# A change to a kernel

A Trainium2 kernel in raw Bass. Each change is traced through the code before it is run; then its result is given, and at the end why.

## The inputs

From the reference program:

~~~python
kernel_name = 'mk_sandwich_d1_jaxref_r8_119b2f'
~~~

The reference program's inputs, by name, type and shape:

~~~text
L0_attn_x_bld: float32 [4, 1024, 128]
L0_attn_Wq: float32 [128, 16, 64]
L0_attn_Wkv_down: float32 [128, 32]
L0_attn_Wk_up: float32 [32, 16, 64]
L0_attn_Wv_up: float32 [32, 16, 64]
L0_attn_Wout: float32 [16, 64, 128]
L0_ffn_ln1_g: float32 [128]
L0_ffn_ln1_b: float32 [128]
L0_ffn_Wqkv: float32 [128, 384]
L0_ffn_Wproj: float32 [128, 128]
L0_ffn_ln2_g: float32 [128]
L0_ffn_ln2_b: float32 [128]
L0_ffn_Wgate: float32 [128, 8]
L0_ffn_W1: float32 [8, 128, 512]
L0_ffn_b1: float32 [8, 512]
L0_ffn_W2: float32 [8, 512, 128]
L0_ffn_b2: float32 [8, 128]
~~~

## The kernel

This version passes the check below. Parts that the changes do not touch are left out, as marked.

~~~python
from contextlib import ExitStack
import concourse.bass as bass
from concourse import mybir
F32 = mybir.dt.float32
F32R = mybir.dt.float32r
BF16 = mybir.dt.bfloat16
U32 = mybir.dt.uint32
ALU = mybir.AluOpType
ACT = mybir.ActivationFunctionType
AX = mybir.AxisListType
P = 128
BANK = 512
BATCH, SEQ, DIM = 4, 1024, 128
TOK = BATCH * SEQ
BLOCKS = TOK // P
SB = SEQ // P
CHUNKS = SEQ // BANK
CB = BANK // P
HEADS, LATENT, KDIM = 16, 32, 64
GROUP = 4
GROUPS = HEADS // GROUP
# ... lines 22 to 24 left out
EXPERTS, HIDDEN, TOPK = 8, 512, 2
CAPACITY = 2 * TOK // EXPERTS
EPS = 1e-5
MASKED = -2.0 ** 126
STACK = 96
ROWS = STACK + 2
RING = 4
UNITS = 12 * GROUP
M_ITEMS = 24
M_PASS = 4 * (M_ITEMS + 2) + 2
class Tally:
    def __init__(self, sem, start=0, per=0):
        self.sem, self.start, self.per = sem, start, per
        self.base, self.n = start, 0
    def turn(self, i):
        self.base, self.n = self.start + i * self.per, 0
    def next(self, k=1):
        self.n += k
        return self.base + self.n
def key_blocks(c):
    return [(kb, max(0, kb - CB * c) * P) for kb in range(CB * (c + 1))]
def max_items():
# ... lines 47 to 88 stand in the diff
        self.scores_ready = sem(f"{name}_scores_ready")
# ... lines 90 to 97 stand in the diff
def build(nc, t, dump=None):
    with ExitStack() as ctx:
        tensors = {}
        def sb(name, shape, dt=F32, scope=ctx):
            tensors[name] = scope.enter_context(nc.sbuf_tensor(name, shape, dt))
            return tensors[name]
        def sem(name):
            return ctx.enter_context(nc.semaphore(name))
        tile_ps = ctx.enter_context(nc.psum_tensor("tile_ps", [P, 2, 2 * BANK], F32))
        score_ps = ctx.enter_context(nc.psum_tensor("score_ps", [P, 2, BANK], F32))
# ... lines 108 to 119 stand in the diff
        mean_var = sb("mean_var", [P, BLOCKS, 2])
        var_eps = sb("var_eps", [P, BLOCKS])
# ... lines 122 to 124 left out
        both = ctx.enter_context(ExitStack())
        q_stack = sb("q_stack", [P, RING, GROUP, SEQ], F32R, both)
# ... lines 127 to 133 stand in the diff
            xn_t = sb("xn_t", [P, TOK], F32, first)
            k_stack1 = sb("k_stack1", [P, RING, SEQ], F32R, first)
            v_blocks1 = sb("v_blocks1", [P, RING, SB, LATENT], F32, first)
# ... lines 137 to 140 left out
            attended = sb("attended", [P, GROUPS, SEQ], F32, first)
            down3 = sb("down3", [P, 3, LATENT], F32, first)
            absorbed_q = sb("absorbed_q", [P, HEADS * LATENT], F32, first)
            absorbed_o = sb("absorbed_o", [P, GROUPS, DIM], F32, first)
# ... lines 145 to 152 left out
        with ExitStack() as between:
# ... lines 154 to 159 left out
            qk_high = sb("qk_high", [P, 2, SEQ], F32R, between)
            qk_low = sb("qk_low", [P, 2, SEQ], F32R, between)
        k_stack2 = sb("k_stack2", [P, RING, GROUP, SEQ], F32R, second)
# ... lines 163 to 168 stand in the diff
        h2_t = sb("h2_t", [P, 2, SEQ], F32, last_part)
        ROUTE = [P, BLOCKS, EXPERTS]
# ... lines 171 to 204 left out
        w_loaded, consts, ones_rows = sem("w_loaded"), sem("consts"), sem("ones_rows")
# ... lines 206 to 209 left out
        a1 = Layer("a1", KDIM ** -0.5, True, LATENT, 3 * GROUP + 2, sem)
        a2 = Layer("a2", HD2 ** -0.5, False, HD2 + 1, 9, sem)
        a1.k_stack, a1.v_blocks = k_stack1, v_blocks1
# ... lines 213 to 225 stand in the diff
        h2_ready, logits_ready = sem("h2_ready"), sem("logits_ready")
        exp_in, exp_out, mask_ready, count_ready = sem("exp_in"), sem("exp_out"), sem("mask_ready"), sem("count_ready")
# ... lines 228 to 236 left out
        def passes(eng, do):
            with eng.Fori(0, BATCH - 1) as i:
                do(i, False)
            do(BATCH - 1, True)
# ... lines 241 to 263 stand in the diff
                for k in range(TOPK):
                    pool.indirect_dma_start(
# ... lines 266 to 276 left out
        def _(sp):
            for b in range(BATCH):
                sp.dma_start(x[:, blocks_of(b), :], tokens(t["x"], b)).then_inc(x_in[b], 16)
                if b == 0:
                    sp.dma_start(wq_raw, t["wq"].rearrange("d h k -> d (h k)")).then_inc(w_loaded, 16)
                    sp.dma_start(wk_raw, t["wk"].rearrange("c h k -> c (h k)")).then_inc(w_loaded, 16)
                    sp.dma_start(wv_raw, t["wv"].rearrange("c h k -> c (h k)")).then_inc(w_loaded, 16)
# ... lines 284 to 291 stand in the diff
                    sp.dma_start(q_stack[STACK + part:STACK + part + 1, r, :, :].bitcast(F32)
                                 .rearrange("p h (n q) -> p (h n) q", q=P),
                                 max_rows[n * part:n * (part + 1), :].bitcast(F32)).then_inc(a.max_in[r], 16)
            def slots_of(a, stack_in):
                tile_done = Tally(a.tile_done, 2, a.pass_tiles)
                for g in range(2):
                    if a.queries:
                        sp.wait_ge(a.tile_done, tile_done.next())
                    stack_in(g, 0)
                sp.wait_ge(a.tile_done, tile_done.next(M_ITEMS + 1))
                max_rows_in(a, 0)
# ... lines 303 to 320 stand in the diff
                for j in range(GROUP):
                    rows = slice(LATENT * j, LATENT * (j + 1))
                    for part, src in enumerate((q_high, q_high, q_low)):
                        sp.dma_start(q_stack[LATENT * part:LATENT * (part + 1), g, j, :].bitcast(F32),
                                     src[rows, :].bitcast(F32)).then_inc(done, 16)
# ... lines 326 to 328 left out
            def stack_in2(g, b):
                done = a2.stack_in[g]
                sp.wait_ge(qk_stored, 16 * 4 * BATCH)
                heads = slice(GROUP * g, GROUP * (g + 1))
# ... lines 333 to 345 left out
            for b in range(BATCH):
                sp.wait_ge(x1_ready, SB * (b + 1))
                sp.dma_start(tokens(x1_dram, b), x[:, blocks_of(b), :]).then_inc(x1_stored, 16)
                for w, dram in enumerate((q_dram, k_dram)):
                    sp.wait_ge(mid_dve, 2 * b + w + 1)
                    for low, src in enumerate((qk_high, qk_low)):
# ... lines 352 to 363 stand in the diff
                sp.dma_start(slots_in[CAPACITY * e:CAPACITY * (e + 1), :].rearrange("(p n) d -> p (n d)", p=P),
                             zeros[:]).then_inc(zeroed, 16)
# ... lines 366 to 395 left out
        def _(act):
# ... lines 397 to 402 left out
            def copy(out, src):
                return act.activation(out, src, ACT.Copy)
# ... lines 405 to 418 left out
            for j in range(GROUP):
                rows, col = slice(LATENT * j, LATENT * (j + 1)), BANK * (j % 2)
# ... lines 421 to 425 left out
            for b in range(BATCH):
                act.wait_ge(pre_ready, n + 1)
                copy(latent[0:STACK, SEQ * b:SEQ * (b + 1)], tile_ps[0:STACK, n % 2, :]).then_inc(high_written, 1)
                n += 1
            drain(latent_rows[:].rearrange("p n c -> p (n c)"), tile_ps[:, n % 2, :])
# ... lines 431 to 452 stand in the diff
                for _ in range(3):
                    square_root(b)
                act.wait_ge(mid_ready, 7 * b + 1)
                copy(h_t[:, b % 2, :], tile_ps[:, (7 * b) % 2, :]).then_inc(mid_act, 1)
# ... lines 457 to 482 left out
            for e in range(EXPERTS):
                act.wait_ge(w_in2[e % 2], 48 * (e // 2 + 1))
                for c in range(2):
                    for f in range(HIDDEN // P):
                        unit = 8 * e + 4 * c + f
# ... lines 488 to 491 left out
                                       bias=b1[:, e, f:f + 1]).then_inc(hid_done, 1)
            for b in range(BATCH):
# ... lines 494 to 501 stand in the diff
            for w, raw in enumerate((wk_raw, wv_raw)):
                for g in range(8):
                    at = (8 * w + g) * LATENT
# ... lines 505 to 507 left out
            for h in range(HEADS):
                k = slice(KDIM * (h % 2), KDIM * (h % 2 + 1))
                col = BANK * (h % 2) + LATENT * (h // 2)
# ... lines 511 to 528 left out
            for b in range(BATCH):
                pe.wait_ge(pre_done, n - 1)
                for c in range(CHUNKS):
                    at = SEQ * b + BANK * c
# ... lines 533 to 542 left out
            def attention(a):
                pe.sem_inc(a.quad_done, 2)
# ... lines 545 to 550 stand in the diff
                    pe.wait_ge(a.tile_done, tile_done.next())
                    tiles += 1
                    return tile_ps[:, (tiles - 1) % 2, :]
                def keys_of(r, h):
                    return a.k_stack[0:ROWS, r, :] if a.queries else a.k_stack[0:ROWS, r, h, :]
                def queries(g, b):
# ... lines 557 to 560 left out
                    last.then_inc(a.tile_ready, 1)
                def max_scores(r, heads, qb):
                    tile = next_tile()
                    keys = (qb + 1) * P
                    for at, h in enumerate(heads):
# ... lines 566 to 575 stand in the diff
                    tile = next_tile()
                    pe.transpose(tile[:, 0:P], max_parts[:].rearrange("p a b -> p (a b)").bitcast(F32),
                                 ident[:]).then_inc(a.tile_ready, 1)
                def score(r, c, kb, off, h, unit):
                    pe.wait_ge(a.probs_ready, probs_ready.next())
# ... lines 581 to 595 stand in the diff
                                         probs[:, (GROUP * quad + h) % 8, off:],
                                         start=kb == 0, stop=True, skip_group_check=True)
                    return last
                def sums(kb, off, quad):
                    for h in range(GROUP):
                        last = pe.matmul(sum_ps[LATENT * h:LATENT * (h + 1), off:], ones[:, 0:LATENT],
                                         probs[:, (GROUP * quad + h) % 8, off:],
                                         start=kb == 0, stop=True, skip_group_check=True)
                    return last
                def turn(drained):
                    pe.wait_ge(a.chunk_free, drained)
                    tile = next_tile()
# ... lines 608 to 613 stand in the diff
                pe.wait_ge(a.stack_in[0], 16 * a.q_dmas)
                for heads, qb in max_items():
                    max_scores(0, heads, qb)
# ... lines 617 to 657 stand in the diff
            pe.wait_ge(a1.tile_done, 2 + A1_TILES)
# ... lines 659 to 666 left out
            for b in range(BATCH):
# ... lines 668 to 682 left out
                for w in range(2):
                    tile = mid_tile(b, 5 + w)
                    for m in range(SB):
# ... lines 686 to 693 stand in the diff
                    pb, pk = divmod(3 * b + k - 2, 3)
# ... lines 695 to 763 left out
        def _(dve):
# ... lines 765 to 789 left out
            def norm_apply(out, src, b, signal=None):
                for n in range(SB * b, SB * (b + 1)):
                    ins = dve.tensor_scalar(out[:, n, :], src[:, n, :], mean_var[:, n, 0:1], rstd[:, n:n + 1],
                                            ALU.subtract, ALU.mult)
                    if signal is not None:
# ... lines 795 to 811 stand in the diff
                norm_apply(xn, x, b, normed)
            for b in range(BATCH):
                dve.wait_ge(high_written, b + 1)
                rows = slice(LATENT, 2 * LATENT)
                dve.tensor_tensor(latent[rows, SEQ * b:SEQ * (b + 1)], tile_ps[rows, (8 + b) % 2, :],
                                  latent[rows, SEQ * b:SEQ * (b + 1)].bitcast(F32), ALU.subtract).then_inc(pre_done, 1)
# ... lines 818 to 829 stand in the diff
                    nonlocal tiles
                    dve.wait_ge(a.tile_ready, tile_ready.next())
                    tile_done.next()
                    tiles += 1
                    return tile_ps[:, (tiles - 1) % 2, :]
                def queries(last_use):
# ... lines 836 to 838 left out
                    dve.tensor_copy(q_high[:], tile).then_inc(a.high_ready, 1)
                    dve.wait_ge(a.high_ready, high_ready.next())
                    dve.tensor_tensor(q_low[:], tile, q_high[:].bitcast(F32), ALU.subtract).then_inc(a.tile_done, 1)
# ... lines 842 to 875 stand in the diff
                    dve.reciprocal(turn_inv[:], tile[:, :, :, HD2:HD2 + 1]).then_inc(a.inverse_ready, 1)
                    dve.wait_ge(a.inverse_ready, inverse_ready.next())
                    out = x[:, bass.ds(i * SB + CB * c, CB), P // GROUP * g:P // GROUP * (g + 1)]
                    for m in range(CB):
# ... lines 880 to 885 stand in the diff
                for heads, qb in max_items():
                    max_scores(heads, qb)
                max_to_rows(None)
                tile_ready.start += a.first_tiles
# ... lines 890 to 913 stand in the diff
            dve.wait_ge(a1.tile_done, 2 + A1_TILES)
            dve.memset(v_tokens[:], 1.0).then_inc(v_ones, 1)
            for b in range(BATCH):
                norm_stats(xn, b)
                norm_apply(xn, xn, b)
                part = blocks_of(b)
                dve.tensor_tensor(x[:, part, :], x[:, part, :], xn[:, part, :], ALU.add).then_inc(x1_ready, SB)
                dve.wait_ge(x1_ready, SB * (b + 1))
                norm_stats(x, b)
                norm_apply(xn, x, b)
# ... lines 924 to 930 stand in the diff
                shape = [P, SB, 2 * HEADS, HD2 // 2]
                cos, sin = (rope[:, k, :, :].unsqueeze(2).broadcast_to(shape) for k in range(2))
# ... lines 933 to 942 left out
                if b:
                    dve.wait_ge(qk_stored, 16 * 4 * b)
                for w in range(2):
                    dve.wait_ge(qk_rounded, 2 * b + w + 1)
# ... lines 947 to 961 stand in the diff
            link(ins)
            for b in range(BATCH):
                part = blocks_of(b)
                dve.wait_ge(post_ready, 3 * b + 2)
                tile = tile_ps[:, (3 * b + 1) % 2, :].rearrange("p (n o) -> p n o", o=DIM)
                dve.tensor_tensor(xn[:, part, :], tile, xn[:, part, :], ALU.add).then_inc(post_dve, 1)
# ... lines 968 to 974 stand in the diff
            dve.wait_ge(logits_ready, 1)
            logits = value_ps[:, 0:BLOCKS * EXPERTS].rearrange("p (n e) -> p n e", e=EXPERTS)
            link(dve.tensor_reduce(row_value[:], logits, AX.X, ALU.max))
            dve.tensor_tensor(r0, logits, wide(row_value[:]), ALU.subtract).then_inc(exp_in, 1)
# ... lines 979 to 1069 left out
~~~

## The check

Each version is built for the chip and then run in the instruction-level simulator with its race detector on. The run must end, and the outputs must be finite and agree with the reference within bounds. A version can fail by a data race, a semaphore race, a deadlock, NaN or inf, wrong values, a read of memory that it has not written, or a refusal by the build. The simulator fills memory that was never written with NaN and refuses most reads of bytes that still belong to an earlier tile.

## Change 1, to the kernel above

~~~diff
--- before.py
+++ after.py
@@ -47,42 +47,56 @@
     short = [((h, h + 1), qb) for qb in range(CB) for h in (0, 2)]
     long = [((h,), qb) for qb in range(CB, SB) for h in range(GROUP)]
     return short + long
-def slot_steps(next_max, sums, turns):
+def pass_steps(layer, last):
     quads = [(c, kb, off) for c in range(CHUNKS) for kb, off in key_blocks(c)]
-    steps, items, done = [], max_items() if next_max else [], 0
-    places = 2 * (len(quads) - 1)
-    for n, quad in enumerate(quads):
-        for h in range(GROUP):
-            steps.append(("score", (quad, h), n))
-            if n and h == 0:
-                steps.append(("values", quads[n - 1], n - 1))
-                if not sums and quads[n - 1][0] != quad[0]:
-                    steps.append(("normalise", quads[n - 1][0], None))
-            if n and h == 2 and sums:
-                steps.append(("sums", quads[n - 1], n - 1))
-                if quads[n - 1][0] != quad[0]:
-                    steps.append(("normalise", quads[n - 1][0], None))
-            if n > 1 and h == 3 and turns and quads[n - 2][0] != quads[n - 1][0]:
-                steps.append(("turn", quads[n - 2][0], None))
-            if h % 2:
-                place = 2 * n + h // 2 + 1
-                want = min(len(items), -(-place * len(items) // places))
-                steps += [("max", item, None) for item in items[done:want]]
-                done = want
-                if next_max and place == places:
-                    steps.append(("max rows", None, None))
-    steps.append(("values", quads[-1], len(quads) - 1))
-    if sums:
-        steps.append(("sums", quads[-1], len(quads) - 1))
-    steps.append(("normalise", CHUNKS - 1, None))
-    if turns:
-        steps.append(("turn", CHUNKS - 1, None))
+    steps, after = [], []
+    def finish(g, c):
+        if layer.sums:
+            return [(g, "inverse", (c, m), None) for m in range(CB)] + [(g, "scale", c, None)]
+        return [(g, "turn", c, None)]
+    for g in range(GROUPS):
+        if layer.queries and not (last and g >= 2):
+            steps.append((g, "queries", None, None))
+        next_max = not (last and g == GROUPS - 1)
+        items, done = max_items() if next_max else [], 0
+        places = 2 * (len(quads) - 1)
+        for n, quad in enumerate(quads):
+            for h in range(GROUP):
+                steps.append((g, "score", (quad, h), n))
+                if h % 2:
+                    place = 2 * n + h // 2 + 1
+                    want = min(len(items), -(-place * len(items) // places))
+                    for item in items[done:want]:
+                        steps.append((g, "max", item, None))
+                        steps += [after.pop(0)] if after else []
+                    done = want
+                    if next_max and place == places:
+                        steps.append((g, "max rows", None, None))
+                if h == 1 and n:
+                    steps.append((g, "values", quads[n - 1], n - 1))
+                if h == 2 and n:
+                    if layer.sums:
+                        steps.append((g, "sums", quads[n - 1], n - 1))
+                    if quads[n - 1][0] != quad[0]:
+                        steps.append((g, "drain", quads[n - 1][0], None))
+                        after = after + finish(g, quads[n - 1][0])
+        steps.append((g, "values", quads[-1], len(quads) - 1))
+        if layer.sums:
+            steps.append((g, "sums", quads[-1], len(quads) - 1))
+        steps.append((g, "drain", CHUNKS - 1, None))
+        steps += after
+        after = finish(g, CHUNKS - 1)
+    steps += after
+    if layer.queries:
+        steps += [(g, "project", half, None) for half in range(2)]
     return steps
+TILED = ("queries", "max", "max rows", "turn", "project")
 class Layer:
     def __init__(self, name, scale, sums, v_width, q_dmas, sem):
         self.scale, self.sums, self.turns, self.v_width, self.q_dmas = scale, sums, not sums, v_width, q_dmas
         self.queries = sums
-        self.pass_tiles = 4 * (M_ITEMS + 1) + (4 + 2 if sums else 8)
+        self.pass_tiles = sum(kind in TILED for _, kind, _, _ in pass_steps(self, False))
+        self.last_tiles = sum(kind in TILED for _, kind, _, _ in pass_steps(self, True))
         self.first_tiles = M_ITEMS + 1 + (2 if sums else 0)
         self.tile_ready = sem(f"{name}_tile_ready")
         self.tile_done = sem(f"{name}_tile_done")
@@ -90,8 +104,11 @@
         self.probs_ready = sem(f"{name}_probs_ready")
         self.quad_done = sem(f"{name}_quad_done")
         self.inverse_ready = sem(f"{name}_inverse_ready")
+        self.inverted = sem(f"{name}_inverted")
         self.chunk_free = sem(f"{name}_chunk_free")
         self.high_ready = sem(f"{name}_high_ready")
+        self.masked = sem(f"{name}_masked")
+        self.mask_turn = sem(f"{name}_mask_turn")
         self.parts_ready = sem(f"{name}_parts_ready")
         self.stack_in = [sem(f"{name}_stack_in{r}") for r in range(RING)]
         self.max_in = [sem(f"{name}_max_in{r}") for r in range(RING)]
@@ -108,12 +125,10 @@
         value_ps = ctx.enter_context(nc.psum_tensor("value_ps", [P, BANK], F32))
         sum_ps = ctx.enter_context(nc.psum_tensor("sum_ps", [P, BANK], F32))
         ident = sb("ident", [P, P])
-        ident_bf = sb("ident_bf", [P, P], BF16)
-        late_key = sb("late_key", [P, P], BF16)
-        late_key_t = sb("late_key_t", [P, P], BF16)
+        late_key = sb("late_key", [P, SEQ], BF16)
         upper = sb("upper", [P, P])
         ones = sb("ones", [P, P])
-        affine = sb("affine", [P, 4, DIM])
+        affine1 = sb("affine1", [P, 2, DIM])
         x = sb("x", [P, BLOCKS, DIM])
         xn = sb("xn", [P, BLOCKS, DIM])
         stats = sb("stats", [P, BLOCKS, 6])
@@ -127,7 +142,7 @@
         probs = sb("probs", [P, 8, BANK], F32, both)
         sum_inv = sb("sum_inv", [P, BANK], F32, both)
         turn_inv = sb("turn_inv", [P, CB, GROUP, 1], F32, both)
-        max_neg = sb("max_neg", [P, GROUP, SB], F32, both)
+        max_of = sb("max_of", [P, GROUP, SB], F32, both)
         max_parts = sb("max_parts", [P, 4, GROUP * SB], F32R, both)
         max_rows = sb("max_rows", [P, P], F32R, both)
         with ExitStack() as first:
@@ -163,6 +178,7 @@
         second.close()
         both.close()
         last_part = ctx.enter_context(ExitStack())
+        affine2 = sb("affine2", [P, 2, DIM], F32, last_part)
         wproj = sb("wproj", [P, DIM], F32, last_part)
         wgate = sb("wgate", [P, EXPERTS], F32, last_part)
         turned = sb("turned", [P, 2, SEQ], F32, last_part)
@@ -213,13 +229,13 @@
         a2.k_stack, a2.v_blocks = k_stack2, v_blocks2
         PRE_TILES = 13
         QUADS = 12
-        A1_TILES = a1.first_tiles + (BATCH - 1) * a1.pass_tiles + a1.pass_tiles - 2 - (M_ITEMS + 1)
-        A2_TILES = a2.first_tiles + BATCH * a2.pass_tiles - (M_ITEMS + 1)
+        A1_TILES, A2_TILES = (a.first_tiles + (BATCH - 1) * a.pass_tiles + a.last_tiles for a in (a1, a2))
         x1_ready, x1_stored, h_ready = sem("x1_ready"), sem("x1_stored"), sem("h_ready")
         mid_loaded = sem("mid_loaded")
         mid_ready, mid_act, mid_dve = sem("mid_ready"), sem("mid_act"), sem("mid_dve")
         qk_drained, qk_turned, qk_rounded = sem("qk_drained"), sem("qk_turned"), sem("qk_rounded")
         qk_stored = sem("qk_stored")
+        cleared = sem("cleared")
         v_ones, stack_cleared = sem("v_ones"), sem("stack_cleared")
         late_loaded = sem("late_loaded")
         post_ready, post_act, post_dve = sem("post_ready"), sem("post_act"), sem("post_dve")
@@ -241,23 +257,45 @@
         @block.gpsimd
         def _(pool):
             pool.memset(ident[:], 0.0).then_inc(consts, 1)
-            pool.memset(ident_bf[:], 0.0).then_inc(consts, 1)
             pool.memset(late_key[:], 0.0).then_inc(consts, 1)
-            pool.memset(late_key_t[:], 0.0).then_inc(consts, 1)
             pool.memset(upper[:], 1.0).then_inc(consts, 1)
             pool.memset(ones[:], 1.0).then_inc(consts, 1)
-            pool.wait_ge(consts, 6)
-            for m in (ident, ident_bf):
-                pool.affine_select(out=m[:], in_=m[:], compare_op=ALU.not_equal, fill=1.0, base=0,
-                                   pattern=[[-1, P]], channel_multiplier=1).then_inc(consts, 1)
-            pool.affine_select(out=late_key[:], in_=late_key[:], compare_op=ALU.is_ge, fill=MASKED, base=0,
+            pool.wait_ge(consts, 4)
+            pool.affine_select(out=ident[:], in_=ident[:], compare_op=ALU.not_equal, fill=1.0, base=0,
                                pattern=[[-1, P]], channel_multiplier=1).then_inc(consts, 1)
-            pool.affine_select(out=late_key_t[:], in_=late_key_t[:], compare_op=ALU.is_ge, fill=MASKED,
-                               base=0, pattern=[[1, P]], channel_multiplier=-1).then_inc(consts, 1)
+            diagonal = late_key[:, SEQ - P:]
+            pool.affine_select(out=diagonal, in_=diagonal, compare_op=ALU.is_ge, fill=MASKED, base=0,
+                               pattern=[[-1, P]], channel_multiplier=1).then_inc(consts, 1)
             pool.affine_select(out=upper[:], in_=upper[:], compare_op=ALU.is_ge, fill=0.0,
                                base=0, pattern=[[1, P]], channel_multiplier=-1).then_inc(consts, 1)
-            pool.wait_ge(consts, 11)
+            pool.wait_ge(consts, 7)
             pool.memset(latent[STACK:P, :].bitcast(F32), 1.0).then_inc(ones_rows, 1)
+            def mask(a):
+                probs_ready = Tally(a.probs_ready, 2, UNITS * GROUPS)
+                turns = Tally(a.masked, 0, SB * GROUPS)
+                def slots(i, last):
+                    probs_ready.turn(i)
+                    for g, kind, what, quad in pass_steps(a, last):
+                        if kind != "score" or what[1] < GROUP - 1:
+                            continue
+                        (c, kb, off), _ = what
+                        exps = probs_ready.next(GROUP)
+                        if kb >= CB * c:
+                            pool.wait_ge(a.probs_ready, exps)
+                            pool.sem_inc(a.mask_turn, 1)
+                            part = probs[:, GROUP * (quad % 2):GROUP * (quad % 2 + 1), off:off + P]
+                            pool.affine_select(out=part, in_=part, compare_op=ALU.is_ge, fill=0.0, base=0,
+                                               pattern=[[0, GROUP], [1, P]], channel_multiplier=-1).then_inc(a.masked, 1)
+                passes(pool, slots)
+            mask(a1)
+            pool.wait_ge(a1.tile_done, 2 + A1_TILES)
+            for rows in (slice(LATENT, 2 * LATENT), slice(2 * LATENT, P)):
+                pool.memset(q_stack[rows].rearrange("p r h q -> p (r h q)").bitcast(F32), 0.0).then_inc(stack_cleared, 1)
+            pool.wait_ge(qk_stored, 16 * 4 * BATCH)
+            pool.wait_ge(stack_cleared, 2)
+            for r in (2, 3):
+                pool.memset(k_stack2[:, r].rearrange("p h q -> p (h q)").bitcast(F32), 1.0).then_inc(stack_cleared, 1)
+            mask(a2)
             pool.wait_ge(zeroed, 16 * EXPERTS)
             pool.wait_ge(routed, 1)
             for n in range(BLOCKS):
@@ -284,8 +322,8 @@
                     sp.dma_start(wout_raw, t["wout"].rearrange("(g two) k o -> (two k) g o", two=2)).then_inc(w_loaded, 16)
                     for r in range(3):
                         sp.dma_start(down3[:, r, :], t["wdown"]).then_inc(w_loaded, 16)
-            for k, name in enumerate(("ln1_g", "ln1_b", "ln2_g", "ln2_b")):
-                sp.dma_start(affine[:, k, :], t[name].partition_broadcast(P)).then_inc(w_loaded, 16)
+            for k, name in enumerate(("ln1_g", "ln1_b")):
+                sp.dma_start(affine1[:, k, :], t[name].partition_broadcast(P)).then_inc(w_loaded, 16)
             def max_rows_in(a, r):
                 for part in range(2):
                     n = GROUP * SB
@@ -303,18 +341,19 @@
                 tile_done.start += a.first_tiles
                 def slots(i, last):
                     tile_done.turn(i)
-                    for g in range(GROUPS):
-                        if not (last and g >= 2):
-                            if a.queries:
-                                sp.wait_ge(a.tile_done, tile_done.next())
-                            else:
-                                sp.wait_ge(a.inverse_ready, 2 * GROUPS * i + 2 * g + 1)
+                    at = -1
+                    for g, kind, what, _ in pass_steps(a, last):
+                        done = tile_done.next() if kind in TILED else None
+                        if kind == "queries":
+                            sp.wait_ge(a.tile_done, done)
                             stack_in((g + 2) % GROUPS, i if g < 2 else i + 1)
-                        if not (last and g == 3):
-                            sp.wait_ge(a.tile_done, tile_done.next(M_ITEMS + 1) + (1 if a.turns else 0))
+                        elif not a.queries and g > at and not (last and g >= 2):
+                            sp.wait_ge(a.inverse_ready, 2 * GROUPS * i + 2 * g + 1)
+                            stack_in((g + 2) % GROUPS, i if g < 2 else i + 1)
+                        if kind == "max rows":
+                            sp.wait_ge(a.tile_done, done)
                             max_rows_in(a, (g + 1) % RING)
-                        if a.turns:
-                            tile_done.next(2)
+                        at = g
                 passes(sp, slots)
             def stack_in1(g, b):
                 done = a1.stack_in[g]
@@ -352,12 +391,14 @@
                         sp.dma_start(dram[b, low].rearrange("h c q -> (h c) q"),
                                      src[:, w, :].bitcast(F32)).then_inc(qk_stored, 16)
             sp.wait_ge(qk_stored, 16 * 4 * BATCH)
-            sp.wait_ge(stack_cleared, 4)
+            sp.wait_ge(stack_cleared, 6)
             sp.wait_ge(v_ones, 1)
             slots_of(a2, stack_in2)
             sp.wait_ge(a2.tile_done, 2 + A2_TILES)
             sp.dma_start(wproj[:], t["wproj"]).then_inc(late_loaded, 16)
             sp.dma_start(wgate[:], t["wgate"]).then_inc(late_loaded, 16)
+            for k, name in enumerate(("ln2_g", "ln2_b")):
+                sp.dma_start(affine2[:, k, :], t[name].partition_broadcast(P)).then_inc(late_loaded, 16)
             sp.dma_start(b1_rows[:], t["b1"].rearrange("e (f p) -> (e f) p", p=P)).then_inc(late_loaded, 16)
             sp.wait_ge(zeroed_src, 1)
             for e in range(EXPERTS):
@@ -431,22 +472,31 @@
             assert n == PRE_TILES
             def exponentials(a):
                 act.sem_inc(a.probs_ready, 2)
+                act.sem_inc(a.chunk_free, 1)
                 scores_ready = Tally(a.scores_ready, 0, UNITS * GROUPS)
-                quad_done = Tally(a.quad_done, 0, QUADS * GROUPS)
+                quad_used = Tally(a.quad_done, 0, QUADS * GROUPS)
+                quad_done = Tally(a.quad_done, 2, QUADS * GROUPS)
+                inverse_ready = Tally(a.inverse_ready, 2, 2 * GROUPS)
                 def slots(i, last):
-                    scores_ready.turn(i)
-                    quad_done.turn(i)
-                    for g in range(GROUPS):
-                        for kind, what, quad in slot_steps(False, a.sums, a.turns):
-                            if kind != "score":
-                                continue
+                    for tally in (scores_ready, quad_used, quad_done, inverse_ready):
+                        tally.turn(i)
+                    for g, kind, what, quad in pass_steps(a, last):
+                        if kind == "score":
                             (c, kb, off), h = what
                             u = GROUP * quad + h
                             if h == 0:
-                                act.wait_ge(a.quad_done, quad_done.next())
+                                act.wait_ge(a.quad_done, quad_used.next())
                             act.wait_ge(a.scores_ready, scores_ready.next())
                             act.activation(probs[:, u % 8, off:], score_ps[:, u % 2, off:], ACT.Exp,
                                            scale=a.scale).then_inc(a.probs_ready, 1)
+                        elif kind == "drain":
+                            act.wait_ge(a.quad_done, quad_done.next(len(key_blocks(what))))
+                            act.wait_ge(a.inverse_ready, inverse_ready.next())
+                            if a.sums:
+                                copy(attended[:, g, BANK * what:BANK * (what + 1)], value_ps[:])
+                                copy(sum_inv[:], sum_ps[:]).then_inc(a.chunk_free, 1)
+                            else:
+                                copy(sum_inv[:], value_ps[:]).then_inc(a.chunk_free, 1)
                 passes(act, slots)
             exponentials(a1)
             for b in range(BATCH):
@@ -494,8 +544,8 @@
                 square_root(b)
         @block.tensor
         def _(pe):
-            pe.wait_ge(consts, 11)
-            pe.wait_ge(w_loaded, 16 * 11)
+            pe.wait_ge(consts, 7)
+            pe.wait_ge(w_loaded, 16 * 9)
             for g in range(8):
                 last = pe.transpose(tile_ps[:, 0, P * g:P * (g + 1)], wq_raw[:, P * g:P * (g + 1)], ident[:])
             last.then_inc(pre_ready, 1)
@@ -545,6 +595,7 @@
                 tile_done = Tally(a.tile_done, 0, a.pass_tiles)
                 probs_ready = Tally(a.probs_ready, 0, UNITS * GROUPS)
                 chunk_free = Tally(a.chunk_free, 0, 2 * GROUPS)
+                masked = Tally(a.masked, 0, SB * GROUPS)
                 tiles = 0
                 def next_tile():
                     nonlocal tiles
@@ -566,10 +617,8 @@
                         for k0 in range(0, keys, BANK):
                             wide = max(2 * P, min(BANK, keys - k0))
                             col = BANK * at + k0
-                            pe.matmul(tile[:, col:col + wide], q_stack[0:STACK, r, h, P * qb:P * (qb + 1)],
-                                      keys_of(r, h)[0:STACK, k0:k0 + wide], start=True, stop=True, skip_group_check=True)
-                        last = pe.matmul(tile[:, BANK * at + keys - P:BANK * at + keys], ident_bf[:], late_key[:],
-                                         start=False, stop=True, skip_group_check=True)
+                            last = pe.matmul(tile[:, col:col + wide], q_stack[0:STACK, r, h, P * qb:P * (qb + 1)],
+                                             keys_of(r, h)[0:STACK, k0:k0 + wide], start=True, stop=True)
                     last.then_inc(a.tile_ready, 1)
                 def max_to_rows(parts):
                     pe.wait_ge(a.parts_ready, parts)
@@ -581,15 +630,15 @@
                     start = min(off, BANK - 2 * P)
                     last = pe.matmul(score_ps[:, unit % 2, start:], keys_of(r, h)[:, P * kb:P * (kb + 1)],
                                      q_stack[0:ROWS, r, h, BANK * c + start:BANK * (c + 1)],
-                                     start=True, stop=True, skip_group_check=True)
-                    if kb >= CB * c:
-                        last = pe.matmul(score_ps[:, unit % 2, off:off + P], ident_bf[:], late_key_t[:],
-                                         start=False, stop=True, skip_group_check=True)
+                                     start=True, stop=True)
                     last.then_inc(a.scores_ready, 1)
                 def values(r, c, kb, off, quad, ready):
                     if kb == 0:
                         pe.wait_ge(a.chunk_free, chunk_free.next())
-                    pe.wait_ge(a.probs_ready, ready)
+                    if kb >= CB * c:
+                        pe.wait_ge(a.masked, masked.next())
+                    else:
+                        pe.wait_ge(a.probs_ready, ready)
                     for h in range(GROUP):
                         v = a.v_blocks[:, r, kb, :] if a.queries else a.v_blocks[:, r, kb, h, :]
                         last = pe.matmul(value_ps[LATENT * h:LATENT * h + a.v_width, off:], v,
@@ -608,6 +657,15 @@
                     for m in range(CB):
                         last = pe.transpose(tile[:, P * m:P * (m + 1)], sum_inv[:, P * m:P * (m + 1)], ident[:])
                     last.then_inc(a.tile_ready, 1)
+                def project(half, scaled):
+                    pe.wait_ge(a.inverse_ready, 2 * scaled + 3)
+                    tile = next_tile()
+                    for m in range(CB):
+                        q = P * (CB * half + m)
+                        for g in range(GROUPS):
+                            mm = pe.matmul(tile[:, P * m:P * (m + 1)], attended[:, g, q:q + P],
+                                           absorbed_o[:, g, :], start=g == 0, stop=g == GROUPS - 1)
+                    mm.then_inc(a.tile_ready, 1)
                 if a.queries:
                     queries(0, 0)
                     queries(1, 0)
@@ -617,41 +675,34 @@
                 max_to_rows(1)
                 tile_done.start += a.first_tiles
                 def slots(i, last):
-                    for tally in (tile_done, probs_ready, chunk_free):
+                    for tally in (tile_done, probs_ready, chunk_free, masked):
                         tally.turn(i)
-                    for g in range(GROUPS):
-                        nxt = (g + 1) % RING
-                        if a.queries and not (last and g >= 2):
+                    at = -1
+                    for g, kind, what, quad in pass_steps(a, last):
+                        if kind == "queries":
                             queries((g + 2) % GROUPS, i if g < 2 else i + 1)
-                        if not (last and g == 3):
-                            pe.wait_ge(a.stack_in[nxt], 16 * a.q_dmas * (i + (1 if g < 3 else 2)))
-                        pe.wait_ge(a.max_in[g], 32 * (i + 1))
-                        exps = UNITS * (GROUPS * i + g) + 2
-                        for kind, what, quad in slot_steps(not (last and g == 3), a.sums, a.turns):
-                            if kind == "score":
-                                score(g, *what[0], what[1], GROUP * quad + what[1])
-                            elif kind == "max":
-                                max_scores(nxt, *what)
-                            elif kind == "max rows":
-                                max_to_rows(GROUPS * i + g + 2)
-                            elif kind == "values":
-                                mm = values(g, *what, quad, exps + GROUP * (quad + 1))
-                                if not a.sums:
-                                    mm.then_inc(a.quad_done, 1)
-                            elif kind == "sums":
-                                sums(*what[1:], quad).then_inc(a.quad_done, 1)
-                            elif kind == "turn":
-                                turn(2 * (GROUPS * i + g) + what + 2)
-                    if a.queries:
-                        pe.wait_ge(a.chunk_free, 2 * GROUPS * (i + 1) + 1)
-                        for half in range(2):
-                            tile = next_tile()
-                            for m in range(CB):
-                                q = P * (CB * half + m)
-                                for g in range(GROUPS):
-                                    mm = pe.matmul(tile[:, P * m:P * (m + 1)], attended[:, g, q:q + P],
-                                                   absorbed_o[:, g, :], start=g == 0, stop=g == GROUPS - 1)
-                            mm.then_inc(a.tile_ready, 1)
+                            continue
+                        if g > at:
+                            if not (last and g == 3):
+                                pe.wait_ge(a.stack_in[(g + 1) % RING], 16 * a.q_dmas * (i + (1 if g < 3 else 2)))
+                            pe.wait_ge(a.max_in[g], 32 * (i + 1))
+                            at = g
+                        if kind == "score":
+                            score(g, *what[0], what[1], GROUP * quad + what[1])
+                        elif kind == "max":
+                            max_scores((g + 1) % RING, *what)
+                        elif kind == "max rows":
+                            max_to_rows(GROUPS * i + g + 2)
+                        elif kind == "values":
+                            mm = values(g, *what, quad, UNITS * (GROUPS * i + g) + 2 + GROUP * (quad + 1))
+                            if not a.sums:
+                                mm.then_inc(a.quad_done, 1)
+                        elif kind == "sums":
+                            sums(*what[1:], quad).then_inc(a.quad_done, 1)
+                        elif kind == "turn":
+                            turn(2 * (GROUPS * i + g) + what + 2)
+                        elif kind == "project":
+                            project(what, GROUPS * i + GROUPS)
                 passes(pe, slots)
             attention(a1)
             pe.wait_ge(mid_loaded, 48)
@@ -686,8 +737,9 @@
                         last = pe.transpose(tile[:, P * m:P * (m + 1)], qk[:, m, DIM * w:DIM * (w + 1)], ident[:])
                     last.then_inc(mid_ready, 1)
             pe.wait_ge(mid_dve, 2 * BATCH)
+            pe.wait_ge(cleared, 1)
             attention(a2)
-            pe.wait_ge(late_loaded, 48)
+            pe.wait_ge(late_loaded, 80)
             pe.wait_ge(a2.tile_done, 2 + A2_TILES)
             def post_tile(b, k):
                 if 3 * b + k >= 2:
@@ -795,17 +847,18 @@
                         ins.then_inc(signal, 1)
                 if signal is None:
                     link(ins)
-            def gain_and_bias(buf, b, k, signal):
+            def gain_and_bias(buf, b, vectors, signal):
                 part = buf[:, blocks_of(b), :]
-                for op, which in ((ALU.mult, k), (ALU.add, k + 1)):
-                    vector = affine[:, which, :].unsqueeze(1).broadcast_to([P, SB, DIM])
+                for which, op in enumerate((ALU.mult, ALU.add)):
+                    vector = vectors[:, which, :].unsqueeze(1).broadcast_to([P, SB, DIM])
                     ins = dve.tensor_tensor(part, part, vector, op)
                     if op == ALU.mult:
                         link(ins)
                     else:
                         ins.then_inc(signal, 1)
             link(dve.memset(max_parts[:].rearrange("p a b -> p (a b)").bitcast(F32), 0.0))
-            dve.wait_ge(w_loaded, 16 * 11)
+            dve.wait_ge(w_loaded, 16 * 9)
+            dve.wait_ge(consts, 7)
             for b in range(BATCH):
                 dve.wait_ge(x_in[b], 16)
                 norm_stats(x, b)
@@ -818,12 +871,10 @@
             def attention(a):
                 dve.sem_inc(a.tile_done, 2)
                 dve.sem_inc(a.inverse_ready, 3)
-                dve.sem_inc(a.chunk_free, 1)
                 tile_ready = Tally(a.tile_ready, 0, a.pass_tiles)
                 tile_done = Tally(a.tile_done, 2, a.pass_tiles)
                 high_ready = Tally(a.high_ready, 0, (2 if a.queries else 1) * GROUPS)
-                quad_done = Tally(a.quad_done, 2, QUADS * GROUPS)
-                inverse_ready = Tally(a.inverse_ready, 3, 2 * GROUPS)
+                inverted = Tally(a.inverted, 0, 2 * GROUPS)
                 chunk_free = Tally(a.chunk_free, 1, 2 * GROUPS)
                 tiles = 0
                 def next_tile():
@@ -842,34 +893,33 @@
                 def max_scores(heads, qb):
                     tile = next_tile()
                     keys = (qb + 1) * P
-                    if len(heads) == 2:
-                        src = tile.rearrange("p (h k) -> p h k", h=2)[:, :, 0:keys]
-                    else:
-                        src = tile[:, 0:keys]
-                    dve.tensor_reduce(max_neg[:, heads[0]:heads[-1] + 1, qb], src, AX.X, ALU.max,
-                                      negate=True).then_inc(a.tile_done, 1)
+                    for at, h in enumerate(heads):
+                        row = tile[:, BANK * at:BANK * at + keys]
+                        ins = dve.tensor_tensor_reduce(row, row, late_key[:, SEQ - keys:], 1.0, MASKED, ALU.add, ALU.max,
+                                                       max_of[:, h, qb:qb + 1])
+                    ins.then_inc(a.tile_done, 1)
                 def max_to_rows(last_use):
                     dve.wait_ge(a.tile_done, tile_done.base + tile_done.n)
-                    flat = max_neg[:].rearrange("p h n -> p (h n)")
-                    dve.tensor_copy(max_parts[:, 0, :], flat).then_inc(a.high_ready, 1)
+                    flat = max_of[:].rearrange("p h n -> p (h n)")
+                    dve.tensor_scalar(max_parts[:, 0, :], flat, -1.0, None, ALU.mult).then_inc(a.high_ready, 1)
                     dve.wait_ge(a.high_ready, high_ready.next())
-                    dve.tensor_tensor(max_parts[:, 1, :], flat, max_parts[:, 0, :].bitcast(F32),
-                                      ALU.subtract).then_inc(a.parts_ready, 1)
+                    dve.scalar_tensor_tensor(out=max_parts[:, 1, :], in0=flat, scalar=-1.0, in1=max_parts[:, 0, :].bitcast(F32),
+                                             op0=ALU.mult, op1=ALU.subtract).then_inc(a.parts_ready, 1)
                     tile = next_tile()
                     if last_use:
                         dve.wait_ge(*last_use)
                     dve.tensor_copy(max_rows[:], tile[:, 0:P]).then_inc(a.tile_done, 1)
-                def normalise(g, c):
-                    dve.wait_ge(a.quad_done, quad_done.next(len(key_blocks(c))))
-                    if a.sums:
-                        dve.wait_ge(a.chunk_free, chunk_free.base + chunk_free.n)
-                        dve.reciprocal(sum_inv[:], sum_ps[:]).then_inc(a.inverse_ready, 1)
-                        dve.wait_ge(a.inverse_ready, inverse_ready.next())
-                        dve.tensor_tensor(attended[:, g, BANK * c:BANK * (c + 1)], value_ps[:], sum_inv[:],
-                                          ALU.mult).then_inc(a.chunk_free, 1)
-                    else:
-                        dve.tensor_copy(sum_inv[:], value_ps[:]).then_inc(a.chunk_free, 1)
-                    chunk_free.next()
+                def inverse(c, m):
+                    part = sum_inv[:, P * m:P * (m + 1)]
+                    if m == 0:
+                        dve.wait_ge(a.chunk_free, chunk_free.next())
+                    ins = dve.reciprocal(part, part)
+                    if m == CB - 1:
+                        ins.then_inc(a.inverted, 1)
+                def scale(g, c):
+                    dve.wait_ge(a.inverted, inverted.next())
+                    part = attended[:, g, BANK * c:BANK * (c + 1)]
+                    dve.tensor_tensor(part, part, sum_inv[:], ALU.mult).then_inc(a.inverse_ready, 1)
                 def turn(g, c, i):
                     tile = next_tile()[:, 0:BANK].rearrange("p (m h v) -> p m h v", m=CB, h=GROUP)
                     dve.wait_ge(a.tile_done, tile_done.base + tile_done.n - 1)
@@ -880,6 +930,7 @@
                         ins = dve.tensor_tensor(out[:, m, :].rearrange("p (h v) -> p h v", h=GROUP), tile[:, m, :, 0:HD2],
                                                 turn_inv[:, m, :, :].broadcast_to([P, GROUP, HD2]), ALU.mult)
                     ins.then_inc(a.tile_done, 1)
+                inverse_ready = Tally(a.inverse_ready, 3, 2 * GROUPS)
                 if a.queries:
                     queries(None)
                     queries((a.stack_in[0], 16 * a.q_dmas))
@@ -890,24 +941,24 @@
                 tile_done.start += a.first_tiles
                 high_ready.start += 3 if a.queries else 1
                 def slots(i, last):
-                    for tally in (tile_ready, tile_done, high_ready, quad_done, inverse_ready, chunk_free):
+                    for tally in (tile_ready, tile_done, high_ready, inverse_ready, inverted, chunk_free):
                         tally.turn(i)
-                    for g in range(GROUPS):
-                        if a.queries and not (last and g >= 2):
+                    for g, kind, what, quad in pass_steps(a, last):
+                        if kind == "queries":
                             queries((a.stack_in[(g + 1) % RING], 16 * a.q_dmas * (i + (1 if g < 3 else 2))))
-                        for kind, what, quad in slot_steps(not (last and g == 3), a.sums, a.turns):
-                            if kind == "max":
-                                max_scores(*what)
-                            elif kind == "max rows":
-                                max_to_rows((a.max_in[g], 32 * (i + 1)))
-                            elif kind == "normalise":
-                                normalise(g, what)
-                            elif kind == "turn":
-                                turn(g, what, i)
-                    if a.queries:
-                        for half in range(2):
+                        elif kind == "max":
+                            max_scores(*what)
+                        elif kind == "max rows":
+                            max_to_rows((a.max_in[g], 32 * (i + 1)))
+                        elif kind == "inverse":
+                            inverse(*what)
+                        elif kind == "scale":
+                            scale(g, what)
+                        elif kind == "turn":
+                            turn(g, what, i)
+                        elif kind == "project":
                             tile = next_tile()
-                            dve.tensor_copy(xn[:, bass.ds(i * SB + CB * half, CB), :],
+                            dve.tensor_copy(xn[:, bass.ds(i * SB + CB * what, CB), :],
                                             tile[:, 0:BANK].rearrange("p (n o) -> p n o", o=DIM)).then_inc(a.tile_done, 1)
                 passes(dve, slots)
             attention(a1)
@@ -924,7 +975,7 @@
                 norm_stats(xn, b)
                 dve.wait_ge(x1_stored, 16 * (b + 1))
                 norm_apply(x, xn, b)
-                gain_and_bias(x, b, 0, h_ready)
+                gain_and_bias(x, b, affine1, h_ready)
                 dve.wait_ge(mid_loaded, 48)
                 dve.wait_ge(qk_drained, 4 * (b + 1))
                 halves = [v[:].rearrange("p n (s two j) -> p n s two j", two=2, j=HD2 // 2) for v in (qk_raw, qk)]
@@ -947,15 +998,15 @@
                     dve.tensor_tensor(qk_low[:, w, :], tile_ps[:, (7 * b + 5 + w) % 2, :],
                                       qk_high[:, w, :].bitcast(F32), ALU.subtract).then_inc(mid_dve, 1)
             dve.wait_ge(qk_stored, 16 * 4 * BATCH)
-            for rows in range(LATENT, STACK, LATENT):
-                dve.memset(q_stack[rows:rows + LATENT].rearrange("p r h q -> p (r h q)").bitcast(U32), 0).then_inc(stack_cleared, 1)
-                dve.memset(k_stack2[rows:rows + LATENT].rearrange("p r h q -> p (r h q)").bitcast(U32), 0).then_inc(stack_cleared, 1)
-            dve.memset(k_stack2[STACK:P].rearrange("p r h q -> p (r h q)").bitcast(F32), 1.0).then_inc(stack_cleared, 1)
-            dve.memset(value_ps[:], 0.0).then_inc(stack_cleared, 1)
-            dve.wait_ge(stack_cleared, 6)
+            dve.wait_ge(stack_cleared, 2)
+            for r in (0, 1):
+                dve.memset(k_stack2[:, r].rearrange("p h q -> p (h q)").bitcast(F32), 1.0).then_inc(stack_cleared, 1)
+            dve.memset(value_ps[:], 0.0).then_inc(cleared, 1)
+            dve.wait_ge(cleared, 1)
             attention(a2)
             dve.wait_ge(a2.tile_done, 2 + A2_TILES)
             dve.memset(zeros[:], 0.0).then_inc(zeroed_src, 1)
+            dve.wait_ge(late_loaded, 80)
             for e in range(EXPERTS):
                 dve.memset(rank[:, :, e], float(EXPERTS - e))
                 ins = dve.memset(first_slot[:, :, e], float(CAPACITY * e - 1))
@@ -968,7 +1019,7 @@
                 dve.wait_ge(post_dve, b + 1)
                 norm_stats(xn, b)
                 norm_apply(x, xn, b)
-                gain_and_bias(x, b, 2, h2_ready)
+                gain_and_bias(x, b, affine2, h2_ready)
             r0, r1, r2 = (r[:] for r in route)
             def wide(v):
                 return v.unsqueeze(2).broadcast_to([P, BLOCKS, EXPERTS])
~~~

### Trace

**Step 1, hunks in order.**
- `pass_steps` replaces `slot_steps`: one list per pass over all groups, with steps `drain`, `inverse`, `scale`, `turn`, `project`; finishing work is deferred through the list `after`. `pass_tiles` and `last_tiles` are now counted from it.
- New semaphores are `inverted`, `masked`, `mask_turn` and `cleared`.
- SBUF: `ident_bf` and `late_key_t` go, `late_key` becomes [P, SEQ] bf16, `affine` splits in two, and `max_neg` becomes `max_of`.
- gpsimd: fewer constants, `affine_select` on `probs`, and memsets of `q_stack` and `k_stack2`.
- sync: waits follow `pass_steps`; two loads move to `late_loaded`.
- scalar: copies `value_ps` and `sum_ps` out at `drain`, and owns `chunk_free`.
- tensor: mask matmuls go; `values` waits `masked`; `turn` and `project` follow `pass_steps`.
- vector: `tensor_tensor_reduce` for the maxima, in-place reciprocals, `scale`, and new clears.

**Step 2, space and counts.** `late_key` takes 2048 bytes where three [P, P] bf16 tensors took 768. `affine1` takes 1024 where `affine` took 2048. The permanent part grows by 256 bytes, with 1024 more in `last_part`. The `consts` increments are 4 memsets and 3 selects, which gives the 7 waited for. `w_loaded` loses two loads, 11 to 9, and `late_loaded` goes from 48 to 80. These agree.

**Step 3, masking on gpsimd.** Does the select touch the right bytes at the right time? Quad n fills `probs` slots 4*(n%2) to 4*(n%2)+3, and the pool takes exactly those, columns `off:off + P`. The condition is query minus key ≥ 0, with fill 0. The pool waits `probs_ready` at 2 + 4*(quads so far). `values` on a diagonal block waits `masked.next()`; there are 4 diagonals in c=0 and 4 in c=1, so 8 = `SB` per group. `sums` follows `values` on the same queue. The exponentials reuse a slot only after `quad_done`, which follows the masked read. Ordered on all sides.

**Step 4, the maxima.** `late_key[:, SEQ - keys:]` ends in the diagonal block, with zeros before it. `tensor_tensor_reduce` has one PSUM input and one SBUF input and writes fp32 back to PSUM, within the limit of one PSUM tensor input that the Trainium skill's page on PSUM states. The sign moves into `max_to_rows` as a factor of -1.0. The second part is (-max) - high, so the sum of the two parts is unchanged in meaning.

**Step 5, the clears before layer a2.** `stack_cleared` receives 2 increments for `q_stack`, 2 from the pool for slots 2 and 3, and 2 from the vector engine for slots 0 and 1. Both second pairs follow a wait for 2, so only the first pair can satisfy it. The sync queue waits 6. Rows 32 to 95 of `k_stack2` not overwritten hold 1.0 against zeros in `q_stack`, a zero product. `value_ps` is zeroed before `cleared`, which the tensor engine awaits.

**Step 6, layer a1 finishing.** `chunk_free` starts at 1 and gains one per drain. `inverse` first waits 2, so it follows the first drain. `inverse_ready` starts at 3; drain j of pass i waits 2 + 8i + j, which asks for j-1 scales in that pass. `project` waits 2*(4i+4)+3 = 8i+11, all eight scales. In the last group no max items exist, but `inverse` and `scale` are vector steps only; that queue reaches them without tensor work in between. a1 proceeds.

**Step 7, layer a2 in an ordinary group.** Here `finish` returns one `turn`, which needs tensor transposes of `sum_inv` before the vector reciprocal. A turn is popped only inside `for item in items[done:want]:` by `steps += [after.pop(0)] if after else []`. There are 24 items over 22 places. At n=0, h=1, place=1 gives want=ceil(24/22)=2, so the previous group's turn comes out after the first item. The c=0 drain stands at n=4, h=2, and its turn comes out at h=3. Quad 4's `values` comes at n=5, h=1. The order works.

**Step 8, layer a2, last pass, g=3.** Does anything pop `after` there? `next_max = not (last and g == GROUPS - 1)` is false, so `items` is empty and the inner loop never runs. Group 2 ended with `after = finish(g, CHUNKS - 1)`, that is [turn(2,1)]. At n=4, h=2 it becomes [turn(2,1), turn(3,0)]. Only `steps += after`, behind quad 11's `values` and drain(3,1), emits them.

Tensor order is therefore: ..., values(quad 3), scores, values(quad 4), ..., values(quad 11), turn(2,1).

Semaphores with i=3:
- drain(3,0) is the 7th drain of the pass. `act.wait_ge(a.inverse_ready, inverse_ready.next())` waits 2+24+7 = 33. The value is 3 plus finished reciprocals, so 30 are required: 24 from earlier passes and six from this one. The sixth is turn(2,1).
- That reciprocal follows the vector's `next_tile()`, which waits `tile_ready` from the tensor engine's turn(2,1).
- values(quad 4) has kb=0 and runs `pe.wait_ge(a.chunk_free, chunk_free.next())`, the 8th of the pass: 24+8 = 32. The value is 1 plus drains, so 31 drains are required: 24 plus seven. The seventh is drain(3,0).

The tensor queue stops at values(quad 4) waiting for drain(3,0). The scalar queue stops at drain(3,0) waiting for turn(2,1)'s reciprocal. The vector queue waits for the tensor queue's transpose, which stands behind values(quad 4).

**Step 9, a way out of the cycle?** Other increments of a2's `inverse_ready` in the printed code are the initial 3 and one per reciprocal in `turn`; `scale` is absent in a2. `chunk_free` gets its initial 1 and one per drain. Neither has slack for the missing one, and `sum_inv` is a single buffer still holding chunk (2,1). No printed line frees it.

**Step 10, weighing.** The masking, maxima, clears and a1 handshakes close. The cycle in a2's last group holds on every schedule, since it follows from the fixed queue orders. The forecast is a deadlock late in layer a2: the run should stop with the tensor, scalar and vector engines waiting on each other.

Verdict before the run: it deadlocks (chance of passing: 3 in 100).

### Result

The version failed with a data race.

~~~text
RaceCondition: Single-core race (core 0)
WRITE(q_stack) without proper synchronization with prior op WRITE(q_stack) that updates a2_stack_in3 to 16, but this WRITE only waited on a2_stack_in3 >= 0. Both are SDMA packets (numbered per (queue, engine) ring, over the whole run, in the order their producers registered them): prior is packets on HWDGE queue of SP (qSPDynamicHW) engines 0,1,2,3,4,5,6,7 (#323 on engine 0); current is packets on HWDGE queue of SP (qSPDynamicHW) engines 0,1,2,3,4,5,6,7 (#332 on engine 0): same ring (engine 0), but no packet from #323 up to (not including) #332 carries DMB or WB, and a bit on the later packet  [cut]
Prior Instruction I-1322 :  SP DMACopy out=[dt.float32@q_stack_set+12288:[[16384, 8], [1024, 4], [1, 1024]], R64[SP_bcreg0_lo:SP_bcreg0_hi]] in=[dt.float32@q_scratch_set:R[SP_tmp_1320][[1024, 8], [8192, 4], [1, 1024]], R64[SP_bcreg0_lo:SP_bcreg0_hi]] queue=qSPDynamicHW mode=Copy oob_is_err=True cce_op=AluOpType.bypass single_packet=False ant_dge_precooked=True  update:S[a2_stack_in3]+=16
Current Instruction I-1343 :  SP DMACopy wait:S[qk_stored]>=256 out=[dt.float32@q_stack_set+12288:[[16384, 8], [1024, 4], [1, 1024]], R64[SP_bcreg0_lo:SP_bcreg0_hi]] in=[dt.float32@q_scratch_set:R[SP_tmp_1320][[1024, 8], [8192, 4], [1, 1024]], R64[SP_bcreg0_lo:SP_bcreg0_hi]] queue=qSPDynamicHW mode=Copy oob_is_err=True cce_op=AluOpType.bypass single_packet=False ant_dge_precooked=True  update:S[a2_stack_in3]+=16
~~~

## Trying a fix

The message names two SP DMAs into one part of q_stack: offset 12288 is slot 3, both add 16 to a2_stack_in3, and the second waited for none of it. In slots_of, slot 3 belongs to g=1. Its first step calls stack_in and sets at to 1. The deferred (0, "turn", 1, None) then reaches the new line `at = g`, which lowers at to 0, so the next g=1 step calls stack_in again. Groups 2 and 3 repeat likewise. The mark must never fall; the tensor queue's mark, set only under `if g > at`, already holds. The same deferral has a second fault, the cycle of step 8: the last group has no items, so turn(2,1) stays behind values(quad 4). Popping there without an item mends it.

~~~diff
--- before.py
+++ after.py
@@ -70,4 +70,6 @@
                         steps.append((g, "max", item, None))
                         steps += [after.pop(0)] if after else []
+                    if after and not next_max:
+                        steps.append(after.pop(0))
                     done = want
                     if next_max and place == places:
@@ -354,5 +356,5 @@
                             sp.wait_ge(a.tile_done, done)
                             max_rows_in(a, (g + 1) % RING)
-                        at = g
+                        at = max(at, g)
                 passes(sp, slots)
             def stack_in1(g, b):
~~~

Each slot is now loaded once per group, so the stack_in counts agree with the tensor queue's 16 * q_dmas per pass. In the last group turn(2,1) comes at n=0 and turn(3,0) at n=4, before values(quad 4); drain(3,0) then finds its 33. Tile totals do not change, since steps only move. The risk is whatever the race hid: the new clears by gpsimd, left-out waits on late_loaded, or numerical bounds after layer a2. Chance of passing: 80 in 100.

The patched version passed the check.

The run confirms the patch: each group that loads a slot now loads it with one call, and layer a2 ends; it was not run on a chip. Both edits cure rather than quiet the check, and nothing of the change is given up. The pop in the last group was not tested alone. "Each slot is now loaded once per group" is false: a slot is loaded once per pass. That the counts agree rests on the left-out body of `stack_in2`, a guess.

## Why change 1 failed

The Trainium skill's page on DMA states that the same queue gives no order between two writes; the repeated call waits on `inverse_ready` for the value already met. Before the change, `for g in range(GROUPS):` made one call per group.

A chip could be harmed too. If each call makes the 9 DMAs of `q_dmas`, pass 0 leaves slot 3 at 288, exactly what the tensor engine awaits in pass 1, so that wait no longer covers pass 1's load (not run).

For the second fault the rule is that a deferred step must come out, on each queue that runs it, ahead of every step there that cannot go on until it is done, and also in a group with no items. The `steps += after` at the end was enough for layer a1, whose deferred steps need no tensor work, but too late for layer a2.

The trace in hindsight. No step traced the sync loop; step 1 only noted "sync: waits follow `pass_steps`". Step 7 had the needed fact: "the previous group's turn comes out after the first item", a step carrying g=0 inside group 1. Running `g > at` and `at = g` over 1, 0, 1 shows the second load.

The counts of step 8 are right (33 for the drain, 32 for `chunk_free`) and its cycle follows from the code, but it misplaces where the tensor queue stops. `score` waits `probs_ready`, and the score of quad 5, head 1 needs the exponential of quad 4, head 3, which stands behind drain(3,0) on the scalar queue. The tensor queue stops there, one step before values(quad 4).

The cycle lies in the last pass of a2, and the race comes in an earlier group. The failing run stopped before it, so the deadlock itself was not run. The patched version does not have it: `if after and not next_max:` pops turn(2,1) at n=0, h=1 and turn(3,0) at n=4, h=3. Step 10's ranking fails because only the handshakes among other engines were weighed.

To carry over. When a step list begins to interleave late steps of one group with the next, run every consumer's "new group" test over the sequence, such as 1, 0, 1, on each engine that reads the list. A marker assigned on every step can fire a load twice and overfill its semaphore.
